# A change to a kernel

A Trainium2 kernel in raw Bass. Each change is traced through the code before it is run; then its result is given, and at the end why.

## The inputs

From the reference program:

~~~python
kernel_name = 'mk_decoder_preln_d1_seqx_r8_916a0b'
~~~

The reference program's inputs, by name, type and shape:

~~~text
x: float32 [4, 256, 256]
ctx_512: float32 [4, 256, 64]
L0_attn_W_in: float32 [4640, 256]
L0_attn_conv_w: float32 [4352, 4]
L0_attn_conv_b: float32 [4352]
L0_attn_D: float32 [32]
L0_attn_z_bias: float32 [256]
L0_attn_W_out: float32 [256, 256]
L0_xattn_W: float32 [1, 128]
L0_xattn_b: float32 [1]
L0_ffn_Wr: float32 [256, 7]
L0_ffn_br: float32 [7]
L0_ffn_gate_bias: float32 [7]
L0_ffn_Wup: float32 [7, 256, 256]
L0_ffn_bup: float32 [7, 256]
L0_ffn_Wgate: float32 [7, 256, 256]
L0_ffn_bgate: float32 [7, 256]
L0_ffn_Wdown: float32 [7, 256, 256]
L0_ffn_bdown: float32 [7, 256]
L0_ffn_Wsu: float32 [256, 256]
L0_ffn_bsu: float32 [256]
L0_ffn_Wsg: float32 [256, 256]
L0_ffn_bsg: float32 [256]
L0_ffn_Wsd: float32 [256, 256]
L0_ffn_bsd: float32 [256]
~~~

## The kernel

This version passes the check below. Parts that the changes do not touch are left out, as marked.

~~~python
from contextlib import ExitStack
import concourse.bass as bass
from concourse import mybir
P = 128
F32 = mybir.dt.float32
F32R = mybir.dt.float32r
I32 = mybir.dt.int32
BF16 = mybir.dt.bfloat16
ALU = mybir.AluOpType
ACT = mybir.ActivationFunctionType
AX = mybir.AxisListType
NSEQ, SEQ, DM = 4, 256, 256
T = NSEQ * SEQ // P
HALF = 512
KD = DM // P
NH, HD, NS = 32, 8, 64
PAIRS = NH // 2
TAPS = 4
C_X, C_B = 0, DM
C_C = C_B + NH * NS
C_Z = C_C + NH * NS
C_A = C_Z + DM
ZA = DM + NH
NE = 8
NR = 7
TOPK = 2
EPS = 1e-5
ROOT_GUESS = 0x5F3759DF - 2**31
# ... lines 29 to 36 stand in the diff
    out_v = out.rearrange("b (c p) d -> p (b c) d", p=P)
    ctx_v = ctx_in.rearrange("b (c p) d -> p (b c) d", p=P)
    cum_dram = nc.dram_tensor("cum_dram", (3, NH * T, P), BF16, kind="Internal").ap()
    ecum_dram = nc.dram_tensor("ecum_dram", (NH * NSEQ, P), F32, kind="Internal").ap()
    with ExitStack() as stack:
        def sb(name, shape, dt=F32):
            return stack.enter_context(nc.sbuf_tensor(name, shape, dt))
        def sem(name):
# ... lines 45 to 53 stand in the diff
        mv = sb("mv", [P, 2 * T, 2])
        var = sb("var", [P, 2 * T])
        bits = sb("bits", [P, 2 * T], I32)
        rstd = sb("rstd", [P, 2 * T])
        nt0 = sb("nt0", [P, 2 * T])
        nt1 = sb("nt1", [P, 2 * T])
        shift = sb("shift", [P, T])
        uth = sb("uth", [P, KD, T * P], F32R)
        utl = sb("utl", [P, KD, T * P], F32R)
        xtok = sb("xtok", [P, T, DM])
        xsd = sb("xsd", [P, NSEQ, DM])
        xn = sb("xn", [P, T, DM])
        zT = sb("zT", [P, KD, T * P])
        yD = sb("yD", [P, KD, T * P])
        yi = sb("yi", [P, KD, T * P])
        sig = sb("sig", [P, T, DM])
        soft = sb("soft", [P, 2 * P])
        dts = sb("dts", [P, 2 * P])
        cum = sb("cum", [P, 2 * P])
        crest = sb("crest", [P, 2 * P])
        cparts = sb("cparts", [P, 3, 2 * P], BF16)
        ecum = sb("ecum", [P, P])
        sdecT = sb("sdecT", [P, P])
        sdec = sb("sdec", [P, NSEQ, NH])
        w_raw = [sb(f"w_raw{i}", [P, 2, DM]) for i in range(2)]
        parts = sb("parts", [P, 8, HALF], F32R)
        wth = [parts[:, i, :].rearrange("p (a k c) -> p a k c", a=2, k=KD) for i in range(2)]
        wtl = [parts[:, 2 + i, :].rearrange("p (a k c) -> p a k c", a=2, k=KD) for i in range(2)]
# ... lines 82 to 94 stand in the diff
        state = sb("state", [P, NSEQ, 2, HD])
        ecx = [sb(f"ecx{i}", [P, NSEQ, P]) for i in range(2)]
        ce = sb("ce", [P, NSEQ, P])
        yev = [sb(f"yev{i}", [P, 2 * P]) for i in range(2)]
        wzh = sb("wzh", [P, KD, DM], F32R)
        wzl = sb("wzl", [P, KD, DM], F32R)
        wa = sb("wa", [P, KD, NH])
        zbc = sb("zbc", [P, KD])
        dcol = sb("dcol", [P, KD])
        woT = sb("woT", [P, KD, DM])
        wi_wj = sb("wi_wj", [CTX, 2])
        wj_rep = sb("wj_rep", [CTX, P])
        xbb = sb("xbb", [P, 1])
# ... lines 108 to 114 stand in the diff
        b_cols = sb("b_cols", [P, NE, 2, KD])
        eb = [sb(f"eb{i}", [P, 2, KD]) for i in range(2)]
        bd = sb("bd", [NE, DM])
        wr_raw = sb("wr_raw", [P, KD, 8])
        wrh = sb("wrh", [P, KD, 8], F32R)
        wrl = sb("wrl", [P, KD, 8], F32R)
        brb = sb("brb", [P, 2, NR])
        lg = sb("lg", [P, T, NR])
        bg = sb("bg", [P, T, NR])
        gt = sb("gt", [P, T, NR, NR])
        ge = sb("ge", [P, T, NR, NR])
        sel = sb("sel", [P, T, NR])
        mx = sb("mx", [P, T])
        prob = sb("prob", [P, T, NE])
        probT = sb("probT", [NE, T * P])
        lgT = probT
        u32 = conv[0][:].rearrange("p a (b n) -> p (a b) n", n=HALF)
        e32 = conv[1][:].rearrange("p a (b n) -> p (a b) n", n=HALF)
        wz_rawz = ew_raw[0][:, 0, :].rearrange("p (a d) -> p a d", a=2)
        wz_rawa = ew_raw[0][0:NH, 1, 0:DM]
        wo_raw = ew_raw[0][:, 2, :].rearrange("p (a d) -> p a d", a=2)
        ctx_raw = ew_raw[1][:, 0, :].rearrange("p (t d) -> p t d", t=T)
        ctxT = ew_raw[1][0:CTX, 1:3, :].rearrange("p a n -> p (a n)")
# ... lines 138 to 146 stand in the diff
            return zT[:, v // 2, HALF * (v % 2):HALF * (v % 2 + 1)]
        x_in = [sem(f"x_in{i}") for i in range(2)]
        w_in = [sem(f"w_in{i}") for i in range(2)]
        taps_in = [sem(f"taps_in{i}") for i in range(2)]
        cum_in = [sem(f"cum_in{i}") for i in range(2)]
        ew_in = [sem(f"ew_in{i}") for i in range(2)]
        wz_in, wo_in, ctx_sm_in = sem("wz_in"), sem("wo_in"), sem("ctx_sm_in")
        small_in, zb_in, brow_in = sem("small_in"), sem("zb_in"), sem("brow_in")
        cum_out, y_out = sem("cum_out"), sem("y_out")
        ecum_out, d_in = sem("ecum_out"), sem("d_in")
        ecx_in = [sem(f"ecx_in{i}") for i in range(2)]
# ... lines 158 to 164 stand in the diff
        ut_turned, uth_done, utl_done = sem("ut_turned"), sem("uth_done"), sem("utl_done")
        w_turned, wth_done, wtl_done = sem("w_turned"), sem("wth_done"), sem("wtl_done")
        wz_turned, wzh_done, wzl_done = sem("wz_turned"), sem("wzh_done"), sem("wzl_done")
        z_done, z_read, a_done = sem("z_done"), sem("z_read"), sem("a_done")
        sp_done, dt_done, cum_done, cpart_done = sem("sp_done"), sem("dt_done"), sem("cum_done"), sem("cpart_done")
        sdecT_done, sdec_turned, cexp_done = sem("sdecT_done"), sem("sdec_turned"), sem("cexp_done")
        x_turned, x_read, y_init, ecum_done = sem("x_turned"), sem("x_read"), sem("y_init"), sem("ecum_done")
        misc_turned, misc_read, wj_done = sem("misc_turned"), sem("misc_read"), sem("wj_done")
        ctx_turned, ctx_read = sem("ctx_turned"), sem("ctx_read")
# ... lines 174 to 180 stand in the diff
        xp_done = sem("xp_done")
        sig_done, sig_scaled = sem("sig_done"), sem("sig_scaled")
        ztanh_done, zgate_done, z_gated = sem("ztanh_done"), sem("zgate_done"), sem("z_gated")
        lg_done, lgT_read = sem("lg_done"), sem("lgT_read")
        yz_done = sem("yz_done")
        o_done, o_read = sem("o_done"), sem("o_read")
        wr_done, gate_done, pexp_in, pexp_done = sem("wr_done"), sem("gate_done"), sem("pexp_in"), sem("pexp_done")
        prob_done, prob_turned, prob_read = sem("prob_done"), sem("prob_turned"), sem("prob_read")
        bdn_done, bdn_read = sem("bdn_done"), sem("bdn_read")
        ewh_done, ewl_done = sem("ewh_done"), sem("ewl_done")
        up_done, up_read, uh_done, ul_done = sem("up_done"), sem("up_read"), sem("uh_done"), sem("ul_done")
        gate2_done, silu2_done, e_done = sem("gate2_done"), sem("silu2_done"), sem("e_done")
        eh_done, el_done, down_done, acc_done = sem("eh_done"), sem("el_done"), sem("down_done"), sem("acc_done")
# ... lines 194 to 216 left out
        block = stack.enter_context(nc.Block())
        @block.sync
        def _(sp):
            def rows(w, m):
                if isinstance(m, int) and m == 0:
                    return w[C_X:C_B].rearrange("(j r) ... -> r j ...", j=2)
                return w[C_B:C_Z].rearrange("(j r) ... -> r j ...", j=2)[bass.ds(P * (m - 1), P)]
            def load_w(m, q):
                at_least(sp, w_turned, m - 1)
                sp.dma_start(w_raw[q][:], rows(W_in, m)).then_inc(w_in[q], 16)
            def load_taps(m, q):
                at_least(sp, tap_done, 12 * (m - 1))
                sp.dma_start(taps[q][:], rows(conv_w, m)).then_inc(taps_in[q], 16)
                for j in range(2):
                    sp.dma_start(tap_b[q][:, j:j + 1], rows(conv_b.unsqueeze(1), m)[:, j, :]).then_inc(taps_in[q], 16)
# ... lines 232 to 243 stand in the diff
                    row = NSEQ * (2 * (m - 1) + j)
                    sp.dma_start(ecx[q][NS * j:NS * (j + 1), :, :],
                                 ecum_dram[row:row + NSEQ, :].partition_broadcast(NS)).then_inc(ecx_in[q], 16)
            def place_y(n, q, halves, landed):
                c0, k = 2 * HD * ((n - 1) % (PAIRS // 2)), (n - 1) // (PAIRS // 2)
                h = slice(halves[0], halves[-1] + 1)
                for i in range(4):
                    src = yev[q][32 * i:32 * i + 2 * HD, :].rearrange("p (h t) -> p h t", h=2)[:, h, :]
                    dst = yi[c0:c0 + 2 * HD, k, :].rearrange("p (h b c t) -> p h b c t", h=2, b=2, c=2)
                    sp.dma_start(dst[:, h, i // 2, i % 2, :], src).then_inc(landed, 16)
            for i in range(2):
                sp.dma_start(xres[:, 4 * i:4 * i + 4, :], x_v[:, 4 * i:4 * i + 4, :]).then_inc(x_in[i], 16)
            load_w(0, 0)
            sp.dma_start(wz_rawz, W_in[C_Z:C_Z + DM, :].rearrange("(a p) d -> p a d", p=P)).then_inc(wz_in, 16)
# ... lines 258 to 272 left out
            for dst, src in ((b_rows[0:NR, :], bup), (b_rows[NR:NE, :], bsu.unsqueeze(0)),
                             (b_rows[NE:NE + NR, :], bgate), (b_rows[NE + NR:2 * NE, :], bsg.unsqueeze(0))):
# ... lines 275 to 277 left out
            for b in range(NSEQ):
                sp.dma_start(cum_dram.rearrange("s (h b c) k -> b h s (c k)", b=NSEQ, c=2)[b],
                             cparts[NH * b:NH * (b + 1), :, :]).then_inc(cum_out, 16)
            sp.wait_ge(ecum_done, 1)
            for b in range(NSEQ):
                sp.dma_start(ecum_dram.rearrange("(h b) k -> b h k", b=NSEQ)[b],
                             ecum[NH * b:NH * (b + 1), :]).then_inc(ecum_out, 16)
            sp.wait_ge(const_done, 3)
            sp.wait_ge(cr1_done, 2)
            sp.wait_ge(cum_out, 16 * NSEQ)
            load_cum(1, 1)
            sp.wait_ge(ecum_out, 16 * NSEQ)
            load_ecx(1, 1)
            load_taps(2, 0)
            for dst, src in ((bd[0:NR, :], bdown), (bd[NR:NE, :], bsd.unsqueeze(0)),
# ... lines 293 to 299 stand in the diff
                    load_cum(n + 1, 1 - q)
                if n > 1:
                    sp.wait_ge(y_read, n - 1)
                    place_y(n - 1, 1 - q, (0, 1), yev_out[1 - q])
                if n < PAIRS:
                    load_ecx(n + 1, 1 - q)
                if n + 3 <= PAIRS:
                    load_w(n + 3, 1 - q)
                if n + 2 <= PAIRS:
                    load_taps(n + 2, q)
            def load_expert(e, q):
                at_least(sp, ewl_done, 3 * (e - 1))
                for j, w in enumerate((Wup, Wgate, Wdown)):
                    sp.dma_start(ew_raw[q][:, j, :].rearrange("p (k d) -> p k d", k=KD),
                                 w[bass.ds(e, 1), :, :].rearrange("e (k p) d -> p (e k) d", p=P)).then_inc(ew_in[q], 16)
# ... lines 315 to 327 left out
                             w.rearrange("(k p) d -> p k d", p=P)).then_inc(ew_in[1], 16)
            for i in range(4):
                sp.wait_ge(acc_done, T * (NE - 1) + 2 * i + 2)
                sp.dma_start(out_v[:, 2 * i:2 * i + 2, :], xres[:, 2 * i:2 * i + 2, :]).then_inc(y_out, 16)
            sp.wait_ge(y_out, 64)
        @block.gpsimd
        def _(pool):
            steps = [0]
            def link(ins):
                steps[0] += 1
                ins.then_inc(const_chain, 1)
                pool.wait_ge(const_chain, steps[0])
# ... lines 340 to 361 stand in the diff
            link(pool.memset(state[:], 0.0))
# ... lines 363 to 375 stand in the diff
                    pool.tensor_copy(xp[q][:, :, j, HD * j:HD * (j + 1)], xtok[:, :, bass.ds(c0 + HD * j, HD)])
                pool.tensor_copy(xs[q][:], xsd[:, :, bass.ds(c0, 2 * HD)]).then_inc(xp_done, 1)
            def by_head(ap):
                return ap.rearrange("p (h d) -> p h d", h=NH)
            pool.wait_ge(d_in, 16 * HD)
            for u in range(4):
                c, h = u // 2, slice(HALF * (u % 2), HALF * (u % 2 + 1))
                pool.wait_ge(tap_done, 3 * (u + 1))
                ins = pool.tensor_scalar(yD[:, c, h], conv[0][:, c, h], dcol[:, c:c + 1], None, ALU.mult)
            ins.then_inc(y_init, 1)
            pool.wait_ge(x_read, 4)
            pool.wait_ge(cexp_done, 1)
            for b in range(NSEQ):
                ins = pool.tensor_tensor(by_head(xsd[:, b, :]), by_head(xtok[:, 2 * b, :]),
                                         sdec[:, b, :].unsqueeze(2).to_broadcast([P, NH, HD]), ALU.mult)
            link(ins)
            prepare(1, 1)
            def decay_c(n, k, q):
                pool.wait_ge(ecx_in[q], 32 * (k + q))
                pool.wait_ge(tap_done, 12 * n + 12)
                at_least(pool, inter_done, n - 1)
                odd = conv[q][:, 1, :].rearrange("p (b c t) -> p b c t", b=NSEQ, c=2)[:, :, 1, :]
# ... lines 398 to 407 stand in the diff
                        pool.tensor_tensor(z_part(v), z_part(v), zgate(v), ALU.mult).then_inc(z_gated, 1)
                    if u == 1:
                        decay_c(n, k, q)
                        if not last(n, 1):
                            at_least(pool, y_done, 4 * (n - 1))
                            prepare(n + 1, 1 - q)
                if isinstance(n, int) and n == PAIRS:
                    pool.wait_ge(sig_done, T)
                    pool.tensor_scalar(sig[:], sig[:], P_SEM / 2, P_SEM / 2, ALU.mult, ALU.add).then_inc(sig_scaled, 1)
            over_pairs(pool, body)
            def expert(e, k, q):
                if isinstance(e, int) and e == 0:
                    pool.wait_ge(misc_read, 2)
                pool.tensor_copy(eb[q][:], b_cols[:, bass.ds(e, 1), :, :].rearrange("p e a k -> p (e a) k")).then_inc(eb_done, 1)
# ... lines 422 to 431 left out
        def _(act):
            steps = [0]
            def link(ins):
                steps[0] += 1
                ins.then_inc(act_chain, 1)
                act.wait_ge(act_chain, steps[0])
            def split_turned(i, b):
                h, k = i % 4 // 2, i % 2
                act.wait_ge(ut_turned, i + 1)
                act.copy(uth[:, k, HALF * h:HALF * (h + 1)], bank[b][:]).then_inc(uth_done, 1)
            def split_w(m, q):
                act.wait_ge(w_turned, m + 1)
                at_least(act, proj_done, 4 * (m - 1))
                act.copy(parts[:, q, :], bank[6][:]).then_inc(wth_done, 1)
# ... lines 446 to 450 left out
                act.activation(conv[q][:, j, HALF * h:HALF * (h + 1)], bank[u % 2][:], ACT.Identity,
                               bias=tap_b[q][:, j:j + 1], scale=taps[q][:, j, TAPS - 1:TAPS]).then_inc(acc_first, 1)
            def normalise(c, tiles, rounds):
                act.wait_ge(norm_done, rounds)
                for i, t in enumerate(tiles):
                    act.activation(xn[:, t, :], xres[:, t, :], ACT.Identity, bias=nt1[:, c + i:c + i + 1],
                                   scale=rstd[:, c + i:c + i + 1]).then_inc(xn2_done, 1)
            def evacuate_z(v):
                act.wait_ge(z_done, v + 1)
                act.activation(z_part(v), bank[2 + v][:], ACT.Identity, bias=zbc[:, v // 2:v // 2 + 1]).then_inc(z_read, 1)
            def evacuate_x(i):
                act.wait_ge(x_turned, i + 1)
# ... lines 463 to 470 stand in the diff
                act.copy(wa[:, k, :], bank[4 + k][:, DM:ZA])
                act.copy(wzh[:, k, :], bank[4 + k][:, 0:DM]).then_inc(wzh_done, 1)
            act.wait_ge(mv_done, 1)
            act.activation(rstd[:, 0:T], mv[:, 0:T, 1], ACT.Sqrt, bias=EPS).then_inc(root_done, 1)
            normalise(4, range(4, 8), 1)
            act.preload_act_table_set("natural_log_exp_and_others")
            for i in range(4):
                split_turned(i, i)
            split_w(1, 1)
            first_tap(0, 0, 0, 0)
            act.wait_ge(a_done, 1)
            link(act.activation(soft[:], bank[7][:, 0:2 * P], ACT.Abs))
# ... lines 483 to 498 left out
            for i in range(2):
                act.wait_ge(ctx_turned, i + 1)
                act.copy(ctxT[:, HALF * i:HALF * (i + 1)], bank[(4, 7)[i]][0:CTX, :]).then_inc(ctx_read, 1)
            act.wait_ge(misc_turned, 1)
            act.copy(b_cols[:].rearrange("p e a k -> p k a e"),
# ... lines 504 to 508 left out
            act.copy(sdec[:].rearrange("p b h -> p (b h)"), bank[7][:, 0:P]).then_inc(cexp_done, 1)
            act.wait_ge(misc_turned, 2)
            act.copy(woT[:].rearrange("p k d -> p (k d)"), bank[5][:]).then_inc(misc_read, 1)
            first_tap(1, 0, 1, 2)
            for i in range(2):
                act.wait_ge(pair_done, i + 1)
                act.copy(sig[:].rearrange("p (b c) d -> p b c d", c=2)[:, 2 * i:2 * i + 2, 0, :],
# ... lines 516 to 533 left out
            def evacuate_y(n, k, q):
                act.wait_ge(y_done, 4 * n)
                at_least(act, yev_out[q], 64 * (k + q - 1))
                act.copy(yev[q][:], bank[7][:, 0:2 * P]).then_inc(y_read, 1)
            def evacuate_half(h):
                act.wait_ge(y_done, 4 * (PAIRS - 1) + 2 * (h + 1))
                c = slice(P * h, P * (h + 1))
                act.copy(yev[0][:, c], y_bank(PAIRS, h)[:, c]).then_inc(y_read, 1)
            def decays(n, u):
                a, b = 4 * (n - 1) + u, u % 2
                act.wait_ge(expo_done, a + 1)
                at_least(act, g_done, a - 1)
                act.activation(dec[b][:], bank[4 + b][:], ACT.Exp).then_inc(exp_done, 1)
            def copy_b(n):
                act.wait_ge(b_turned, n)
                at_least(act, st_done, n - 1)
                act.copy(btok[:].rearrange("p b k -> p (b k)"), bank[6][:]).then_inc(b_read, 1)
            def copy_state(n):
# ... lines 552 to 554 left out
                for j in range(2):
                    r = slice(NS * j, NS * (j + 1))
                    act.copy(state[r, :, j, :], s_v[r, :, j, :]).then_inc(st_read, 1)
            def split_weights(e, q, j):
                act.copy(ewh[q][:, j, :, :].rearrange("p k d -> p (k d)"), ew_raw[q][:, j, :]).then_inc(ewh_done, 1)
# ... lines 560 to 609 left out
            def copy_logits(i):
                act.wait_ge(lg_done, i + 1)
                act.copy(lgT[:, HALF * i:HALF * (i + 1)], bank[4 + i][0:NE, :]).then_inc(lgT_read, 1)
            def expert(e, k, q):
                first = isinstance(e, int) and e == 0
                act.wait_ge(eb_done, e + 1)
                for v in range(4):
# ... lines 617 to 625 left out
                    if first:
                        act.wait_ge(up_read, v + 1)
                        act.copy(uh[:, v, :], u32[:, v, :]).then_inc(uh_done, 1)
# ... lines 629 to 636 left out
                def round_e(v):
                    act.wait_ge(e_done, 4 * e + v + 1)
                    at_least(act, down_done, 4 * e)
                    act.copy(eh[:, v, :], e32[:, v, :]).then_inc(eh_done, 1)
                for v in range(4):
# ... lines 642 to 647 left out
                    if first and v == 0:
                        for i in range(2):
                            act.wait_ge(prob_turned, i + 1)
                            act.copy(probT[:, HALF * i:HALF * (i + 1)], bank[4 + i][0:NE, :]).then_inc(prob_read, 1)
# ... lines 652 to 654 left out
        def _(dve):
            steps = [0]
            def link(ins):
                steps[0] += 1
                ins.then_inc(dve_chain, 1)
                dve.wait_ge(dve_chain, steps[0])
# ... lines 661 to 670 left out
            def inverse_roots(s):
                link(dve.tensor_scalar(var[:, s], mv[:, s, 1], EPS, None, ALU.add))
                link(dve.tensor_scalar(bits[:, s], var[:, s].bitcast(I32), 1, None, ALU.logical_shift_right))
                link(dve.tensor_scalar(rstd[:, s].bitcast(I32), bits[:, s], -1, ROOT_GUESS, ALU.mult, ALU.add))
                h, e = nt0, nt1
                link(dve.scalar_tensor_tensor(out=h[:, s], in0=rstd[:, s], scalar=0.5, in1=var[:, s],
                                              op0=ALU.mult, op1=ALU.mult))
                for i in range(3):
                    link(dve.tensor_tensor(e[:, s], h[:, s], rstd[:, s], ALU.mult))
                    if i < 2:
                        dve.scalar_tensor_tensor(out=h[:, s], in0=e[:, s], scalar=1.5, in1=h[:, s],
                                                 op0=ALU.subtract, op1=ALU.mult)
                    link(dve.scalar_tensor_tensor(out=rstd[:, s], in0=e[:, s], scalar=1.5, in1=rstd[:, s],
                                                  op0=ALU.subtract, op1=ALU.mult))
                means_by_roots(s)
            def means_by_roots(s):
                dve.scalar_tensor_tensor(out=nt1[:, s], in0=mv[:, s, 0], scalar=-1.0, in1=rstd[:, s],
                                         op0=ALU.mult, op1=ALU.mult).then_inc(norm_done, 1)
            def roots_of_x(s):
# ... lines 690 to 694 left out
                link(dve.scalar_tensor_tensor(out=h[:, s], in0=rstd[:, s], scalar=-0.5, in1=var[:, s],
                                              op0=ALU.mult, op1=ALU.mult))
                link(dve.tensor_tensor(e[:, s], h[:, s], rstd[:, s], ALU.mult))
                link(dve.scalar_tensor_tensor(out=rstd[:, s], in0=e[:, s], scalar=1.5, in1=rstd[:, s],
                                              op0=ALU.add, op1=ALU.mult))
                means_by_roots(s)
            def normalise(first, tiles):
                for i, t in enumerate(tiles):
                    c = first + i
                    dve.tensor_scalar(xn[:, t, :], xres[:, t, :], mv[:, c, 0:1], rstd[:, c:c + 1],
                                      ALU.subtract, ALU.mult).then_inc(xn_done, 1)
            def rest_turned(i, b):
                h, k = i % 4 // 2, i % 2
                s = slice(HALF * h, HALF * (h + 1))
# ... lines 709 to 714 left out
            def other_taps(m, q, u, ds=range(1, TAPS)):
# ... lines 716 to 718 left out
                if ds[0] == 1:
                    dve.wait_ge(acc_first, 4 * m + u + 1)
                for d in ds:
                    if d > 1:
                        dve.wait_ge(tap_done, 3 * (4 * m + u) + d - 1)
                    dve.scalar_tensor_tensor(
                        out=dst[:, :, d:SEQ], in0=src[:, :, 0:SEQ - d], scalar=taps[q][:, j, TAPS - 1 - d:TAPS - d],
                        in1=dst[:, :, d:SEQ], op0=ALU.mult, op1=ALU.add).then_inc(tap_done, 1)
            def from_x(t):
                dve.wait_ge(x_in[t // 4], 16)
                return xres[:, t, :]
            dve.memset(carry[:], 1.0)
            moments(0, range(T), from_x, mv_done)
            roots_of_x(slice(0, T))
            normalise(0, range(4))
            rest_w(0, 0)
            for k in range(KD):
                dve.wait_ge(wzh_done, k + 1)
                dve.tensor_tensor(wzl[:, k, :], bank[4 + k][:, 0:DM], f32(wzh[:, k, :]), ALU.subtract).then_inc(wzl_done, 1)
# ... lines 738 to 744 stand in the diff
            dve.scalar_tensor_tensor(out=dts[:], in0=bank[7][:, 0:2 * P], scalar=0.0, in1=soft[:],
                                     op0=ALU.max, op1=ALU.add).then_inc(dt_done, 1)
            dve.wait_ge(dt_done, 1)
            dve.tensor_tensor_scan(cum[:], carry[:], dts[:], 0.0, ALU.mult, ALU.subtract).then_inc(cum_done, 1)
            other_taps(0, 0, 2)
            dve.wait_ge(cum_done, 1)
            link(dve.tensor_copy(cparts[:, 0, :], cum[:]))
            link(dve.tensor_tensor(crest[:], cum[:], cparts[:, 0, :], ALU.subtract))
            link(dve.tensor_copy(cparts[:, 1, :], crest[:]))
            link(dve.tensor_tensor(crest[:], crest[:], cparts[:, 1, :], ALU.subtract))
            dve.tensor_copy(cparts[:, 2, :], crest[:]).then_inc(cpart_done, 1)
            other_taps(0, 0, 3)
            dve.wait_ge(ctx_sm_in, 32)
            dve.tensor_copy(wj_rep[:], wi_wj[:, 1:2].to_broadcast([CTX, P])).then_inc(wj_done, 1)
# ... lines 759 to 762 left out
            def gate_y(k, half):
# ... lines 764 to 769 left out
                c = slice(HALF * half, HALF * (half + 1))
                dve.tensor_tensor(yi[:, k, c], yi[:, k, c], yD[:, k, c], ALU.add).then_inc(y_sum, 1)
                dve.wait_ge(y_sum, 2 * k + half + 1)
                dve.tensor_tensor(yi[:, k, c], yi[:, k, c], zT[:, k, c], ALU.mult).then_inc(yz_done, 1)
            def split_router():
# ... lines 775 to 777 left out
                link(dve.tensor_copy(wrh[:, :, 0:NR], wr_raw[:, :, 0:NR]))
                dve.tensor_tensor(wrl[:, :, 0:NR], wr_raw[:, :, 0:NR], f32(wrh[:, :, 0:NR]),
                                  ALU.subtract).then_inc(wr_done, 1)
            def rest_weights(e, q, j):
                dve.wait_ge(ewh_done, 3 * e + j + 1)
                dve.tensor_tensor(ewl[q][:, j, :, :].rearrange("p k d -> p (k d)"), ew_raw[q][:, j, :],
                                  f32(ewh[q][:, j, :, :].rearrange("p k d -> p (k d)")), ALU.subtract).then_inc(ewl_done, 1)
            def body(n, k, q):
                for u in range(4):
# ... lines 787 to 794 left out
                    at_least(dve, y_done, a - 1)
                    dve.scalar_tensor_tensor(out=g[b][:], in0=dec[b][:], scalar=1.0, in1=bank[2 + b][:],
                                             op0=ALU.min, op1=ALU.mult).then_inc(g_done, 1)
# ... lines 798 to 811 left out
            def from_projection(t):
                dve.wait_ge(o_done, t // 2 + 1)
                return bank[t // 2][:, DM * (t % 2):DM * (t % 2 + 1)]
# ... lines 815 to 817 left out
            def second_block(tiles):
                s = slice(tiles[0], tiles[-1] + 1)
                dve.wait_ge(norm_done, 2 + tiles[0] // 4)
                link(dve.tensor_scalar(nt0[:, s], rstd[:, s], 1 - P_SEM, 1.0, ALU.mult, ALU.add))
                link(dve.tensor_scalar(shift[:, s], nt1[:, s], 1 - P_SEM, None, ALU.mult))
                for t in tiles:
                    dve.scalar_tensor_tensor(out=xres[:, t, :], in0=from_projection(t), scalar=nt0[:, t:t + 1],
                                             in1=sig[:, t, :], op0=ALU.mult, op1=ALU.add).then_inc(o_read, 1)
            moments(0, range(4), from_projection)
            gate_y(1, 1)
            inverse_roots(slice(0, 4))
# ... lines 829 to 832 left out
            inverse_roots(slice(4, 12))
# ... lines 834 to 838 left out
            inverse_roots(slice(12, 16))
# ... lines 840 to 844 left out
            def route():
                dve.wait_ge(gate_done, 1)
                dve.wait_ge(const_done, 3)
                link(dve.tensor_tensor(lg[:], bank[6][:, 0:T * 8].rearrange("p (t e) -> p t e", t=T)[:, :, 0:NR],
                                       brb[:, 0:1, :].to_broadcast([P, T, NR]), ALU.add))
                link(dve.tensor_tensor(bg[:], lg[:], brb[:, 1:2, :].to_broadcast([P, T, NR]), ALU.add))
                me = bg[:].unsqueeze(3).to_broadcast([P, T, NR, NR])
                other = bg[:].unsqueeze(2).to_broadcast([P, T, NR, NR])
                dve.tensor_tensor(gt[:], other, me, ALU.is_gt)
                link(dve.tensor_tensor(ge[:], other, me, ALU.is_ge))
                link(dve.tensor_tensor(ge[:].rearrange("p t a b -> p t (a b)"), ge[:].rearrange("p t a b -> p t (a b)"),
                                       earlier[:].rearrange("p a b -> p (a b)").unsqueeze(1).to_broadcast([P, T, NR * NR]),
                                       ALU.mult))
                link(dve.tensor_tensor(gt[:], gt[:], ge[:], ALU.max))
                link(dve.tensor_reduce(sel[:], gt[:], AX.X, ALU.add))
                link(dve.tensor_scalar(sel[:], sel[:], TOPK - 0.5, None, ALU.is_lt))
                link(dve.tensor_scalar(bg[:], sel[:], -NEG, NEG, ALU.mult, ALU.add))
                link(dve.tensor_tensor(lg[:], lg[:], sel[:], ALU.mult))
                link(dve.tensor_tensor(lg[:], lg[:], bg[:], ALU.add))
                link(dve.tensor_reduce(mx[:], lg[:], AX.X, ALU.max))
                dve.tensor_tensor(lg[:], lg[:], mx[:].unsqueeze(2).to_broadcast([P, T, NR]), ALU.subtract).then_inc(pexp_in, 1)
# ... lines 866 to 868 left out
                dve.tensor_tensor(prob[:, :, 0:NR], lg[:], mx[:].unsqueeze(2).to_broadcast([P, T, NR]),
                                  ALU.mult).then_inc(prob_done, 1)
            def accumulate(e):
                for t in range(T):
                    dve.wait_ge(down_done, 4 * e + t // 2 + 1)
                    dve.scalar_tensor_tensor(out=xres[:, t, :], in0=bank[4 + t // 2][:, DM * (t % 2):DM * (t % 2 + 1)],
                                             scalar=prob[:, t, bass.ds(e, 1)], in1=xres[:, t, :],
                                             op0=ALU.mult, op1=ALU.add).then_inc(acc_done, 1)
            def expert(e, k, q):
                first, second, final = (isinstance(e, int) and e == i for i in (0, 1, NE - 1))
                if second:
                    for t in range(T):
                        dve.wait_ge(bdn_done, t // 2 + 1)
                        dve.scalar_tensor_tensor(out=xres[:, t, :], in0=bank[4 + t // 2][:, DM * (t % 2):DM * (t % 2 + 1)],
# ... lines 883 to 896 left out
                for v in range(4):
                    dve.wait_ge(silu2_done, 4 * e + v + 1)
                    dve.tensor_tensor(e32[:, v, :], e32[:, v, :], u32[:, v, :], ALU.mult).then_inc(e_done, 1)
# ... lines 900 to 907 left out
        def _(pe):
# ... lines 909 to 947 left out
            def keep_warm(b, operand, count):
                for _ in range(count):
                    pe.matmul(bank[b][:, 0:operand.shape[1]], operand[:, 0:P], operand, start=True, stop=True)
            pe.wait_ge(const_done, 1)
            turn_w(0, 0, 0, lambda: None)
            pe.wait_ge(wz_in, 32)
            for k in range(KD):
                for j in range(2):
                    pe.transpose(bank[4 + k][:, j * P:(j + 1) * P], wz_rawz[:, j, k * P:(k + 1) * P], ident[:])
                pe.transpose(bank[4 + k][:, DM:ZA], wz_rawa[:, k * P:(k + 1) * P], ident[0:NH, 0:NH]).then_inc(wz_turned, 1)
# ... lines 958 to 961 left out
            def project_z(v):
                c, h = slice(P * (v // 2), P * (v // 2 + 1)), slice(HALF * (v % 2), HALF * (v % 2 + 1))
# ... lines 964 to 1021 left out
            ins.then_inc(misc_turned, 1)
            project(1, 1, 2)
            pe.wait_ge(x_read, 4)
            pe.wait_ge(misc_read, 1)
            pe.wait_ge(wj_done, 1)
            for i in range(2):
                pe.matmul(bank[2 + i][:], wj_rep[:], ctxT[:, HALF * i:HALF * (i + 1)], start=True, stop=True).then_inc(pair_done, 1)
            for t in range(T):
                ins = pe.matmul(bank[6][:, t:t + 1], ctxT[:, t * P:(t + 1) * P], wi_wj[:, 0:1], start=True, stop=True)
            ins.then_inc(pair_done, 1)
            turn_w(2, 1, 0, lambda: pe.wait_ge(pair_read, 3))
            project(1, 1, 3)
            pe.wait_ge(misc_read, 2)
# ... lines 1035 to 1041 stand in the diff
                first = u == 0 or (isinstance(n, int) and n == PAIRS and u == 2)
                final = u == 3 or (isinstance(n, int) and n == PAIRS and u == 1)
                for i in range(4):
                    ins = pe.matmul(y_bank(n, h)[32 * i:32 * i + 2 * HD, P * h:P * (h + 1)], xp[q][:, 4 * h + i, j, :],
                                    g[j][:, i * P:(i + 1) * P], start=first, stop=final)
                ins.then_inc(y_done, 1)
            def new_state(n, q):
                pe.wait_ge(b_read, n)
                pe.wait_ge(xp_done, n)
                for b in range(NSEQ):
                    ins = pe.matmul(bank[6][:, b * 2 * HD:(b + 1) * 2 * HD], btok[:, b, :], xs[q][:, b, :],
                                    start=True, stop=True)
                ins.then_inc(st_done, 1)
# ... lines 1055 to 1062 left out
                if h == 1:
                    ins.then_inc(inter_done, 1)
            def residual(t):
                if t < 4:
                    pe.wait_ge(tap_done, 12 * PAIRS + 9 + 3 * (t // 2))
                pe.matmul(bank[t // 2][:, DM * (t % 2):DM * (t % 2 + 1)], ident[:], xres[:, t, :],
                          start=(t % 2 == 0), stop=False)
            def onto_o(k, t):
                pe.wait_ge(yz_done, 2 * k + t // 4 + 1)
                ins = pe.matmul(bank[t // 2][:, DM * (t % 2):DM * (t % 2 + 1)], yi[:, k, t * P:(t + 1) * P], woT[:, k, :],
                                start=False, stop=(k == KD - 1 and t % 2 == 1))
                if k == KD - 1 and t % 2:
                    ins.then_inc(o_done, 1)
# ... lines 1076 to 1085 stand in the diff
                for i in range(4):
                    s = slice((4 * h + i) * P, (4 * h + i + 1) * P)
                    for j in range(2):
                        r = slice(NS * j, NS * (j + 1))
                        ins = pe.matmul(bank[2 + j][:, i * P:(i + 1) * P], conv[q][r, 0, s], conv[q][r, 1, s],
                                        start=True, stop=True)
                ins.then_inc(cb_done, 1)
            def turn_b(n, q):
                pe.wait_ge(wtl_done, min(n + 2, PAIRS + 1) if isinstance(n, int) else n + 2)
                for i in range(NSEQ):
                    ins = pe.transpose(bank[6][:, i * P:(i + 1) * P], conv[q][:, 0, 2 * i * P:(2 * i + 1) * P], ident[:])
                ins.then_inc(b_turned, 1)
            def passes(m, q, u, span):
# ... lines 1099 to 1129 left out
            def last_pair(n, k, q):
# ... lines 1131 to 1151 left out
                pe.wait_ge(g_done, 4 * PAIRS)
# ... lines 1153 to 1167 left out
            def up(e, q, tiles=range(4)):
                pe.wait_ge(ewl_done, 3 * e + 1)
                for v in tiles:
                    n, m = v // 2, v % 2
                    s = slice(HALF * n, HALF * (n + 1))
                    c = slice(P * m, P * (m + 1))
# ... lines 1174 to 1176 left out
                    three(bank[v][:], lambda k: [(ewh[q][:, 0, k, c], uth[:, k, s]), (ewh[q][:, 0, k, c], utl[:, k, s]),
                                                 (ewl[q][:, 0, k, c], uth[:, k, s])], KD).then_inc(up_done, 1)
            def gate(e, q, tiles=range(4)):
                pe.wait_ge(ewl_done, 3 * e + 2)
                for v in tiles:
                    n, m = v // 2, v % 2
                    c = slice(P * m, P * (m + 1))
# ... lines 1184 to 1186 left out
                    three(bank[v][:], lambda k: [(ewh[q][:, 1, k, c], uh[:, 2 * n + k, :]),
                                                 (ewh[q][:, 1, k, c], ul[:, 2 * n + k, :]),
                                                 (ewl[q][:, 1, k, c], uh[:, 2 * n + k, :])], KD).then_inc(gate2_done, 1)
            def down(e, q):
                pe.wait_ge(ewl_done, 3 * e + 3)
                for t in range(T):
# ... lines 1193 to 1202 left out
                    s = slice((t % 4) * P, (t % 4 + 1) * P)
                    ins = three(bank[4 + t // 2][:, DM * (t % 2):DM * (t % 2 + 1)],
                                lambda k: [(eh[:, 2 * n + k, s], ewh[q][:, 2, k, :]), (eh[:, 2 * n + k, s], ewl[q][:, 2, k, :]),
# ... lines 1206 to 1208 left out
            def logits(i):
                pe.wait_ge(wr_done, 1)
                pe.wait_ge(utl_done, 6 + 2 * i)
                s = slice(HALF * i, HALF * (i + 1))
# ... lines 1213 to 1225 left out
            def down_biases():
                pe.wait_ge(prob_read, 2)
                pe.wait_ge(small_in, 5 * 16)
                for i in range(4):
                    for t in range(2):
                        tt = 2 * i + t
                        ins = pe.matmul(bank[4 + i][:, DM * t:DM * (t + 1)], probT[:, tt * P:(tt + 1) * P], bd[:],
# ... lines 1233 to 1258 left out
_OUTS = [((NSEQ, SEQ, DM), 'float32')]
# ... lines 1260 to 1277 left out
~~~

## The check

Each version is built for the chip and then run in the instruction-level simulator with its race detector on. The run must end, and the outputs must be finite and agree with the reference within bounds. A version can fail by a data race, a semaphore race, a deadlock, NaN or inf, wrong values, a read of memory that it has not written, or a refusal by the build. The simulator fills memory that was never written with NaN and refuses most reads of bytes that still belong to an earlier tile. The race detector takes semaphore waits and drains, with what follows from them, as order. Queue order serves between TensorE's matmuls and transposes, except in the row-tile case below; on another engine it does not order a compute instruction's write after an earlier compute instruction's read, whatever the distance. It also counts as data races, when nothing orders them, two engines on one PSUM bank and 32-partition quadrant, reads included; two matmuls from different row tiles of one tiling mode into one bank and quadrant; and two Pool instructions in which different Q7 cores both read or both write the same 16 partitions, the cores being counted from each operand's start partition. A wait on an engine's compute instruction covers its earlier compute instructions. Most reads of SBUF or PSUM bytes last written under another tensor's name are refused, padding included.

## Change 1, to the kernel above

~~~diff
--- before.py
+++ after.py
@@ -29,8 +29,8 @@
 P_SEM = 0.6
 NEG = -1e30
 CTX = 64
-BLOCK = 16
-STEP0, STEPS = 32, P // BLOCK - 1
+STEPS = NS
+ROWS = STEPS + 32
 def decoder_layer(nc, x, ctx_in, W_in, conv_w, conv_b, D, z_bias, W_out, xw, xb, Wr, br, gate_bias,
                   Wup, bup, Wgate, bgate, Wdown, bdown, Wsu, bsu, Wsg, bsg, Wsd, bsd, out):
     x_v = x.rearrange("b (c p) d -> p (b c) d", p=P)
@@ -45,9 +45,8 @@
             return stack.enter_context(nc.semaphore(name))
         bank = [stack.enter_context(nc.psum_tensor(f"bank{i}", [P, HALF], F32)) for i in range(8)]
         ident = sb("ident", [P, P])
-        tab = sb("tab", [STEP0 + STEPS, P])
+        tab = sb("tab", [ROWS, 2, P])
         carry = sb("carry", [P, 2 * P])
-        causal = sb("causal", [P, P])
         earlier = sb("earlier", [P, NR, NR])
         xres = sb("xres", [P, T, DM])
         stats = sb("stats", [P, 2 * T, 6])
@@ -82,13 +81,15 @@
         conv = [sb(f"conv{i}", [P, 2, T * P]) for i in range(2)]
         taps = [sb(f"taps{i}", [P, 2, TAPS]) for i in range(2)]
         tap_b = [sb(f"tap_b{i}", [P, 2]) for i in range(2)]
-        cl = [sb(f"cl{i}", [STEP0 + STEPS, 2, P], BF16) for i in range(2)]
+        cl = [sb(f"cl{i}", [ROWS, 2, P], BF16) for i in range(2)]
         with ExitStack() as scan:
-            cr = [scan.enter_context(nc.sbuf_tensor(f"cr{i}", [STEP0 + STEPS, 2, T, P], BF16)) for i in range(2)]
+            cr = [[scan.enter_context(nc.sbuf_tensor(f"cr{i}_{a}", [ROWS, 2, T, P], BF16)) for a in range(2)]
+                  for i in range(2)]
             dec = [scan.enter_context(nc.sbuf_tensor(f"dec{i}", [P, HALF], F32)) for i in range(2)]
             g = [scan.enter_context(nc.sbuf_tensor(f"g{i}", [P, HALF], F32)) for i in range(2)]
         uh = sb("uh", [P, 4, HALF], F32R)
         ul = sb("ul", [P, 4, HALF], F32R)
+        ewl1 = sb("ewl1", [P, 3, KD, DM], F32R)
         xp = [sb(f"xp{i}", [P, T, 2, 2 * HD]) for i in range(2)]
         xs = [sb(f"xs{i}", [P, NSEQ, 2 * HD]) for i in range(2)]
         btok = sb("btok", [P, NSEQ, P])
@@ -108,7 +109,7 @@
         si = sb("si", [P, T])
         ew_raw = [sb(f"ew_raw{i}", [P, 3, KD * DM]) for i in range(2)]
         ewh = [sb(f"ewh{i}", [P, 3, KD, DM], F32R) for i in range(2)]
-        ewl = [sb(f"ewl{i}", [P, 3, KD, DM], F32R) for i in range(2)]
+        ewl = [sb("ewl0", [P, 3, KD, DM], F32R), ewl1]
         eh = parts[:, 0:4, :]
         el = parts[:, 4:8, :]
         b_rows = sb("b_rows", [2 * NE, DM])
@@ -138,9 +139,9 @@
         def f32(ap):
             return ap.bitcast(F32)
         def rows_wide():
-            return tab[0:STEP0, 0:T].unsqueeze(1).unsqueeze(3).to_broadcast([STEP0, 2, T, P])
-        def steps_wide():
-            return tab[STEP0:STEP0 + STEPS, :].unsqueeze(1).unsqueeze(1).to_broadcast([STEPS, 2, T, P])
+            return tab[STEPS:ROWS, 0, 0:T].unsqueeze(1).unsqueeze(3).to_broadcast([ROWS - STEPS, 2, T, P])
+        def steps_wide(a):
+            return tab[0:STEPS, a, :].unsqueeze(1).unsqueeze(1).to_broadcast([STEPS, 2, T, P])
         def zgate(v):
             return ew_raw[1][:, v, :] if v < 3 else w_raw[1][:].rearrange("p a d -> p (a d)")
         def z_part(v):
@@ -158,7 +159,7 @@
         yev_out = [sem(f"yev_out{i}") for i in range(2)]
         y16_out = [sem(f"y16_out{i}") for i in range(2)]
         const_chain, const_done = sem("const_chain"), sem("const_done")
-        cr1_done, cr0_done = sem("cr1_done"), sem("cr0_done")
+        cr1_done = sem("cr1_done")
         dve_chain, act_chain = sem("dve_chain"), sem("act_chain")
         mv_done, root_done = sem("mv_done"), sem("root_done")
         norm_done, xn_done, xn2_done = sem("norm_done"), sem("xn_done"), sem("xn2_done")
@@ -174,7 +175,7 @@
         pair_done, pair_read = sem("pair_done"), sem("pair_read")
         proj_done, acc_first, tap_done = sem("proj_done"), sem("acc_first"), sem("tap_done")
         expo_done, exp_done, cb_done = sem("expo_done"), sem("exp_done"), sem("cb_done")
-        g_done, masked, y_done = sem("g_done"), sem("masked"), sem("y_done")
+        g_done, y_done = sem("g_done"), sem("y_done")
         b_turned, b_read, st_done, st_read = sem("b_turned"), sem("b_read"), sem("st_done"), sem("st_read")
         inter_done, ce_done, y_read, y_sum = sem("inter_done"), sem("ce_done"), sem("y_read"), sem("y_sum")
         eb_done = sem("eb_done")
@@ -232,12 +233,13 @@
             def load_cum(m, q):
                 at_least(sp, expo_done, 4 * (m - 2))
                 for s in range(3):
-                    sp.dma_start(cl[q][T * s:T * s + T, :, :],
+                    sp.dma_start(cl[q][STEPS + T * s:STEPS + T * s + T, :, :],
                                  cum_dram[s, bass.ds(2 * T * (m - 1), 2 * T), :]
                                  .rearrange("(j t) k -> t j k", j=2)).then_inc(cum_in[q], 16)
-                sp.dma_start(cr[q][24:27, :, :, :].rearrange("s j t k -> s (j t k)"),
-                             cum_dram[:, bass.ds(2 * T * (m - 1), 2 * T), :]
-                             .rearrange("s r k -> s (r k)")).then_inc(cum_in[q], 16)
+                for a in range(2):
+                    sp.dma_start(cr[q][a][STEPS + 3 * T:STEPS + 3 * T + 3, :, :, :].rearrange("s j t k -> s (j t k)"),
+                                 cum_dram[:, bass.ds(2 * T * (m - 1), 2 * T), :]
+                                 .rearrange("s r k -> s (r k)")).then_inc(cum_in[q], 16)
             def load_ecx(m, q):
                 at_least(sp, ce_done, m - 2)
                 for j in range(2):
@@ -293,7 +295,6 @@
                              (brb[:, 0, :], br.partition_broadcast(P)), (brb[:, 1, :], gate_bias.partition_broadcast(P)),
                              (wr_raw[:, :, 0:NR], Wr.rearrange("(k p) e -> p k e", p=P))):
                 sp.dma_start(dst, src).then_inc(small_in, 16)
-            sp.wait_ge(cr0_done, 2)
             for n in range(1, PAIRS + 1):
                 q = n % 2
                 if n < PAIRS:
@@ -340,22 +341,22 @@
             link(pool.memset(ident[:], 0.0))
             pool.affine_select(out=ident[:], in_=ident[:], compare_op=ALU.not_equal, fill=1.0,
                                base=0, pattern=[[-1, P]], channel_multiplier=1).then_inc(const_done, 1)
-            rows, steps_of = tab[0:STEP0, 0:T], tab[STEP0:STEP0 + STEPS, :]
+            rows, steps_of = tab[STEPS:ROWS, 0, 0:T], tab[0:STEPS, :, :]
+            pool.wait_ge(const_done, 1)
             link(pool.memset(rows, 0.0))
-            link(pool.memset(steps_of, NEG))
+            link(pool.memset(steps_of, 0.0))
             for s in range(3):
                 link(pool.affine_select(out=rows, in_=rows, compare_op=ALU.not_equal, fill=-1.0, base=-T * s,
                                         pattern=[[-1, T]], channel_multiplier=1))
-            link(pool.affine_select(out=steps_of, in_=steps_of, compare_op=ALU.is_ge, fill=0.0, base=0,
-                                    pattern=[[1, P]], channel_multiplier=-BLOCK))
-            link(pool.affine_select(out=steps_of, in_=steps_of, compare_op=ALU.is_ge, fill=0.0, base=BLOCK - 1,
-                                    pattern=[[-1, P]], channel_multiplier=BLOCK))
+            link(pool.affine_select(out=steps_of, in_=steps_of, compare_op=ALU.not_equal, fill=NEG, base=0,
+                                    pattern=[[-(STEPS - 1), 2], [1, P]], channel_multiplier=-1))
+            link(pool.memset(tab[0:1, 1, 0:STEPS], NEG))
             pool.memset(earlier[:], 1.0).then_inc(const_done, 1)
             for q in (1, 0):
                 link(pool.memset(cl[q][:], 1.0))
-                link(pool.affine_select(out=cl[q][STEP0:STEP0 + STEPS, :, :], in_=cl[q][STEP0:STEP0 + STEPS, :, :],
-                                        compare_op=ALU.is_ge, fill=0.0, base=-BLOCK,
-                                        pattern=[[0, 2], [1, P]], channel_multiplier=-BLOCK))
+                lower = cl[q][0:STEPS, :, :].rearrange("r j (a k) -> r j a k", a=2)
+                link(pool.affine_select(out=lower, in_=lower, compare_op=ALU.is_ge, fill=0.0, base=-1,
+                                        pattern=[[0, 2], [1, 2], [1, STEPS]], channel_multiplier=-1))
             pool.wait_ge(xn_done, 4)
             link(pool.affine_select(out=earlier[:], in_=earlier[:], compare_op=ALU.is_gt, fill=0.0,
                                     base=0, pattern=[[1, NR], [-1, NR]], channel_multiplier=0))
@@ -363,13 +364,10 @@
             for q in range(2):
                 link(pool.memset(xp[q][:], 0.0))
             link(pool.memset(prob[:], 1.0))
-            link(pool.memset(causal[:], 1.0))
-            pool.affine_select(out=causal[:], in_=causal[:], compare_op=ALU.is_ge, fill=0.0,
-                               base=0, pattern=[[1, P]], channel_multiplier=-1).then_inc(const_done, 1)
-            pool.wait_ge(const_done, 3)
-            pool.tensor_copy(cr[0][0:STEP0, :, :, :], rows_wide()).then_inc(cr0_done, 1)
-            pool.tensor_copy(cr[0][STEP0:STEP0 + STEPS, :, :, :], steps_wide()).then_inc(cr0_done, 1)
-            pool.wait_ge(cr0_done, 2)
+            for q, a in ((1, 1), (0, 0), (0, 1)):
+                for part, wide in ((slice(STEPS, ROWS), rows_wide()), (slice(0, STEPS), steps_wide(a))):
+                    link(pool.tensor_copy(cr[q][a][part, :, :, :], wide))
+            pool.memset(carry[:, P:P + 1], 0.0).then_inc(const_done, 1)
             def prepare(m, q):
                 c0 = 2 * HD * (m - 1)
                 for j in range(2):
@@ -398,10 +396,6 @@
                 pool.tensor_tensor(ce[:], odd, ecx[q][:], ALU.mult).then_inc(ce_done, 1)
             def body(n, k, q):
                 for u in range(4):
-                    pool.wait_ge(g_done, 4 * (n - 1) + u + 1)
-                    g_v = g[u % 2][:].rearrange("p (i k) -> p i k", k=P)
-                    pool.tensor_tensor(g_v, g_v, causal[:].unsqueeze(1).to_broadcast([P, 4, P]),
-                                       ALU.mult).then_inc(masked, 1)
                     if isinstance(n, int) and PAIRS - 2 <= n < PAIRS and 1 <= 4 * (n - PAIRS + 2) + u <= 4:
                         v = (u - 1) % 4
                         pool.wait_ge(zgate_done, v + 1)
@@ -463,8 +457,8 @@
                 act.copy(xtok[:, 2 * i:2 * i + 2, :].rearrange("p t d -> p (t d)"), bank[2 + i % 2][:]).then_inc(x_read, 1)
             act.preload_act_table(ACT.Sqrt)
             act.wait_ge(const_done, 2)
-            act.copy(cr[1][0:STEP0, :, :, :], rows_wide()).then_inc(cr1_done, 1)
-            act.copy(cr[1][STEP0:STEP0 + STEPS, :, :, :], steps_wide()).then_inc(cr1_done, 1)
+            act.copy(cr[1][0][STEPS:ROWS, :, :, :], rows_wide()).then_inc(cr1_done, 1)
+            act.copy(cr[1][0][0:STEPS, :, :, :], steps_wide(0)).then_inc(cr1_done, 1)
             split_w(0, 0)
             for k in range(KD):
                 act.wait_ge(wz_turned, k + 1)
@@ -738,7 +732,6 @@
             for i in range(4):
                 rest_turned(i, i)
             rest_w(1, 1)
-            dve.memset(carry[:, P:P + 1], 0.0)
             other_taps(0, 0, 0)
             other_taps(0, 0, 1)
             dve.wait_ge(sp_done, 1)
@@ -1035,7 +1028,7 @@
             pe.wait_ge(cexp_done, 1)
             def weigh(n, q, u):
                 a, h, j = 4 * (n - 1) + u, u // 2, u % 2
-                pe.wait_ge(masked, a + 1)
+                pe.wait_ge(g_done, a + 1)
                 if u == 0:
                     pe.wait_ge(xp_done, n)
                     at_least(pe, y_read, n - 1)
@@ -1076,10 +1069,12 @@
             def exponents(n, k, q, u):
                 h, j = u // 2, u % 2
                 if u == 0:
-                    pe.wait_ge(cum_in[q], 64 * (k + q))
+                    pe.wait_ge(cum_in[q], 80 * (k + q))
                 at_least(pe, exp_done, 4 * (n - 1) + u - 1)
-                pe.matmul(bank[4 + j][:], cl[q][:, j, :], cr[q][:, j, 4 * h:4 * h + 4, :].rearrange("p t k -> p (t k)"),
-                          start=True, stop=True).then_inc(expo_done, 1)
+                for a in range(2):
+                    ins = pe.matmul(bank[4 + j][NS * a:NS * (a + 1), :], cl[q][:, j, NS * a:NS * (a + 1)],
+                                    cr[q][a][:, j, 4 * h:4 * h + 4, :].rearrange("p t k -> p (t k)"), start=True, stop=True)
+                ins.then_inc(expo_done, 1)
             def b_dot_c(n, q, h):
                 pe.wait_ge(tap_done, 12 * n + (9, 12)[h])
                 at_least(pe, g_done, 4 * (n - 1) + 2 * h)
~~~

### Trace

1. The hunks in order.
- Constants: BLOCK and STEP0 go; STEPS = 64, ROWS = 96.
- Buffers: `tab` becomes [96,2,128] F32; `causal` goes; `cl` is [96,2,128] BF16.
- `cr` becomes four [96,2,8,128] tensors; `ewl1` is allocated just after `ul`, outside `scan`; `ewl` = ["ewl0", ewl1].
- Helpers: `rows_wide` uses tab rows 64..95, `steps_wide(a)` rows 0..63.
- Semaphores `cr0_done` and `masked` go.
- `load_cum`: the cl part moves to rows 64..87; two DMAs fill cr rows 88..90.
- sync: `sp.wait_ge(cr0_done, 2)` goes.
- gpsimd: new tables, three cr tensors filled, and `pool.memset(carry[:, P:P + 1], 0.0).then_inc(const_done, 1)`.
- Pool mask multiply on `g` goes.
- scalar: fills `cr[1][0]`.
- vector: `dve.memset(carry[:, P:P + 1], 0.0)` goes.
- tensor: `weigh` waits on g_done; `exponents` waits for 80 per round and issues two matmuls into partition halves of bank[4+j].

2. Is the new mask exact? `lower` keeps 1 where a + k - 1 - r >= 0. `steps_of` gets NEG where p = r + 63a, and row 0 of a=1 gets NEG on columns 0..63.
- a=0, source k: rows r < k contribute NEG at t = r, so t < k is masked.
- a=1, source 64+k: r=0 masks t = 0..63, and r = 1..k masks t = 64..63+k, so t < 64+k is masked.

For source 0 nothing is masked; for source 127 (k=63) t = 0..126 is. This equals the removed causal test t - p >= 0. The exponent of about -1e30 gives 0, and `ALU.min` followed by a product with a finite value gives 0. The values hold.

3. The remaining rows: cl rows 64..87 hold the cum parts and meet -1 where r = T*s + t; rows 88..90 of cl stay 1.0 and meet the cum parts in cr. Rows 91..95 are 1.0 against 0. So cum[t] - cum[k] results, and all 96 rows are written.

4. The matmul halves: K = 96, M = 64, N = 512, output partitions 0..63 and 64..127 of one bank. Both start at row 0, so they share a row tile and differ in column tile. The Trainium skill states that `first_mm` clears only the quadrants written, so the second `start=True` leaves the first half intact. `expo_done` rises on the last one, and matmuls complete in program order. The count per round stays 1.

5. `cum_in`: 3 + 2 DMAs give 80 per load, matching `80 * (k + q)`. For m=1 on q=1, k=0 it is 80. Nothing is left over.

6. Are the cr fills ordered before the DMAs into rows 88..90? SP waits `const_done` 3 and `cr1_done` 2 before `load_cum(1, 1)`. Pool's six copies are each linked before the third increment. ACT's two fills of `cr[1][0]` carry `cr1_done`. `cr[0]` is loaded later by the same SP. This closes, and so does the dropped `cr0_done`.

7. `tab` seen by ACT: it waits `const_done` 2, raised after linked table writes. `masked` has no remaining printed user; `weigh` takes `g_done` at the same count a+1.

8. Does anything order Pool's new carry write against the DVE accesses of `carry`? The first DVE access is `dve.memset(carry[:], 1.0)`, before `normalise(0, range(4))`. Pool passes `pool.wait_ge(xn_done, 4)`, which covers that memset, so write after write is ordered.

9. The second DVE access is the read in `dve.tensor_tensor_scan(cum[:], carry[:], dts[:], ...)`. The waits printed just in front are `dve.wait_ge(sp_done, 1)` and `dve.wait_ge(dt_done, 1)`. `dt_done` comes from DVE itself; `sp_done` is the softplus result from the ACT chain on `soft`. Pool publishes the carry write only through `const_done` 3.
- ACT's printed wait before the softplus is `const_done` 2.
- PE's printed one is `const_done` 1.
- DVE's only printed wait for 3 is in `route()`, much later.
- SP's wait for 3 stands behind the cum stores, which themselves need `cpart_done` in the nature of their source, after the scan.

So Pool's write and the scan's read of column 128 have no printed order. Before the change, DVE wrote this column itself, and `dt_done` on a later DVE instruction covered it. Now Pool has xp and prob memsets and six copies of 2048 elements per partition in front of its memset, so the scan can even read 1.0 there. Lines 661–670, 716–718 and 483–498 are omitted, but the diff leaves them unchanged. This is a data race on SBUF.

10. Now the space under `scan`. Per-partition bytes:
- each cr: 2·8·128·2 = 4096, four make 16384;
- dec 2 × 2048 and g 2 × 2048, so the region is 24576, with g[1] at 22528..24575.

After the scope ends, uh takes 0..8191, ul 8192..16383, and ewl1 (3·2·256·4 = 6144) 16384..22527. Formerly the region was 16384, which uh and ul filled exactly.

11. What takes 22528 onward? The next allocation is xp[0], 8·2·16·4 = 1024 bytes, then xp[1], another 1024. If freed bytes are handed out in order, as the earlier exact fit suggests, xp[0] and xp[1] lie on g[1]. Both are live together: `weigh` multiplies `xp[q][:, 4 * h + i, j, :]` by `g[j]`. DVE writes g[1] at u=1 of pair 1 with `at_least(dve, y_done, 0)`, without a printed wait for `weigh` u=0, which reads xp[1]. That is a second data race. Then `weigh` u=1 would read xp[1] bytes last written as g[1], a refused read, but later.

12. ewl1 over dec and g[0]: its writer is DVE's `rest_weights`; the call sites for q=1 are omitted, so this stays open and later anyway.

13. Ranking: the carry race in the scan comes first, in the prologue, and exists on every schedule because no printed semaphore joins Pool's third `const_done` to DVE. The xp/g[1] overlap follows in pair 1, starting as a race and continuing as a stale read. The mask algebra and counts are sound. The forecast is a data race.

Verdict before the run: it fails with a data race (chance of passing: 4 in 100).

### Result

The version failed with a data race.

~~~text
RaceCondition: Single-core race (core 0)
WRITE(carry) without proper synchronization with prior op READ(carry) which is DVE instruction #43, but this WRITE is only synchronized with DVE instructions through #27.
Prior Instruction I-1598 : DVE TensorScalarPtr wait:S[dt_done]>=1 out=[dt.float32@cum_set:[[256, 128], [1, 256]]] in=[dt.float32@carry_set:[[256, 128], [1, 256]], 0, dt.float32@dts_set:[[256, 128], [1, 256]]] op0=AluOpType.mult reverse0=False op1=AluOpType.subtract reverse1=False apply_transpose=False is_tensor_scalar_addr=False is_scalar_tensor_tensor=True is_tensor_tensor_scan=True negate_second_output=False  update:S[cum_done]++1
Current Instruction I-534 :  PL Memset wait:S[const_chain]>=23 out=[dt.float32@carry_set+128:[[256, 128], [1, 1]]] mode=Const constant=0  update:S[const_done]++1
~~~

## Trying a fix

Step 9 found it: I-534, Pool's `carry` memset at `const_chain` 23, is ordered only after DVE #27, while the scan I-1598 is DVE #43. DVE must write column 128 itself. Step 11's overlap of `xp` with `g[1]` needs 2048 more late bytes; `probT` supplies 4096.

~~~diff
--- before.py
+++ after.py
@@ -91,4 +91,5 @@
         ul = sb("ul", [P, 4, HALF], F32R)
         ewl1 = sb("ewl1", [P, 3, KD, DM], F32R)
+        probT = sb("probT", [NE, T * P])
         xp = [sb(f"xp{i}", [P, T, 2, 2 * HD]) for i in range(2)]
         xs = [sb(f"xs{i}", [P, NSEQ, 2 * HD]) for i in range(2)]
@@ -128,5 +129,4 @@
         mx = sb("mx", [P, T])
         prob = sb("prob", [P, T, NE])
-        probT = sb("probT", [NE, T * P])
         lgT = probT
         u32 = conv[0][:].rearrange("p a (b n) -> p (a b) n", n=HALF)
@@ -364,9 +364,8 @@
             for q in range(2):
                 link(pool.memset(xp[q][:], 0.0))
-            link(pool.memset(prob[:], 1.0))
             for q, a in ((1, 1), (0, 0), (0, 1)):
                 for part, wide in ((slice(STEPS, ROWS), rows_wide()), (slice(0, STEPS), steps_wide(a))):
                     link(pool.tensor_copy(cr[q][a][part, :, :, :], wide))
-            pool.memset(carry[:, P:P + 1], 0.0).then_inc(const_done, 1)
+            pool.memset(prob[:], 1.0).then_inc(const_done, 1)
             def prepare(m, q):
                 c0 = 2 * HD * (m - 1)
@@ -733,4 +732,5 @@
                 rest_turned(i, i)
             rest_w(1, 1)
+            dve.memset(carry[:, P:P + 1], 0.0)
             other_taps(0, 0, 0)
             other_taps(0, 0, 1)
~~~

DVE again writes the column, and `dt_done` covers it before the scan. The `prob` memset carries the third `const_done`, which `route` awaits. `uh`, `ul`, `ewl1` and `probT` fill 26624 bytes, past the 24576 of `scan`, so `xp` is clear, and the total stays equal. `probT` is written after `lg_done`, behind every read of `g[1]`. The risk left is the unprinted call that first writes `ewl1` over `dec` and `g[0]`. Chance of passing: 80 in 100.

The patched version passed the check.

The run confirms that the carry race is gone; the patched version was not run on a chip. The patch cures it and gives up one part of the change, Pool's write of column 128. "DVE must write column 128 itself" is too strong: Pool could keep it if the scan waited on that write. No run tested the move of `probT` alone. That it clears `xp` assumes bytes go out in order; "behind every read of `g[1]`" rests on left-out call sites.

## Why change 1 failed

The rule, from the check and the message, is that two engines' accesses to the same SBUF bytes, at least one of them a write, must be ordered by semaphore waits or drains. Before the change DVE both zeroed column 128 of `carry` and scanned it, and `dt_done`, raised by a later DVE instruction, covered the zeroing.

A chip would be harmed: the Trainium skill's architecture page says engines run in parallel and unsynchronised access is a real hazard. In the reported order the scan multiplies by 1.0 at column 128, so the first half's sum runs on into the second.

The trace in hindsight. The forecast was right. Step 9 decided it. One phrase there is false: Pool publishes the write "only through `const_done` 3". Later Pool increments, such as `y_init` and `xp_done`, cover it too, though no printed wait in front of the scan is for either. Its remark on `cpart_done` rested on left-out lines. Step 13's "no printed semaphore joins Pool's third `const_done` to DVE" holds only in front of the scan, since `route()` waits for it later, as step 9 says.

Step 11 was not reached by the failing run, and it assumes the allocator's order and left-out waits. Its sums recount: `g[1]` at 22528..24575, two `xp` of 1024 bytes. In the patched version `probT` takes 22528..26623 if bytes go out in order, so that overlap was never put to the test. Step 12 stays open in its left-out call sites; the patched version, which keeps `ewl1` where it was, passed the check.

To carry over. When an initialising write moves to another engine, list every other access to those bytes, on any engine, and find what orders each of them before or after the new write; an order that came from the old engine's own later increment does not move with it.
